# A change to a kernel

A Trainium2 kernel in raw Bass. Each change is traced through the code before it is run; then its result is given, and at the end why.

## The inputs

The reference program's inputs, by name, type and shape:

~~~text
x: float32 [8, 128, 256]
ctx_2048: float32 [8, 128, 256]
g_xattn: float32 [2]
g_ffn: float32 [2]
L0_xattn_ssm_kernel: float32 [16, 256]
L0_xattn_D: float32 [16]
L0_ffn_base_W: float32 [256, 256]
L0_ffn_router_W: float32 [32, 256]
L0_ffn_A: float32 [64, 256]
L0_ffn_B: float32 [256, 64]
L0_ffn_biases: float32 [64]
L1_xattn_wq: float32 [256, 256]
L1_xattn_bq: float32 [256]
L1_xattn_wkv: float32 [512, 256]
L1_xattn_bkv: float32 [512]
L1_xattn_wp: float32 [256, 256]
L1_xattn_bp: float32 [256]
L1_ffn_gate: float32 [8, 256]
L1_ffn_expert_bias: float32 [8]
L1_ffn_w1: float32 [8, 128, 256]
L1_ffn_w2: float32 [8, 256, 128]
L1_ffn_w3: float32 [8, 128, 256]
L1_ffn_shared_w1: float32 [128, 256]
L1_ffn_shared_w2: float32 [256, 128]
L1_ffn_shared_w3: float32 [128, 256]
~~~

## The kernel

This version passes the check below. Parts that the changes do not touch are left out, as marked.

~~~python
from contextlib import ExitStack
import concourse.bass as bass
from concourse import mybir
F32 = mybir.dt.float32
BF16 = mybir.dt.bfloat16
F16 = mybir.dt.float16
ALU = mybir.AluOpType
ACT = mybir.ActivationFunctionType
AX = mybir.AxisListType
P = 128
VW = 32
NB = 8
DM = 256
NH0, HD0 = 16, 8
NL = DM // P
NH1, HD1 = 16, 16
NR, RP, TOPK = 64, 2, 8
NE, HID = 8, 128
GT = 4
NG = NB // GT
EPS = 1e-5
QMAX = 127.0
SMIN = 1e-8
LORA = TOPK * 16.0 / TOPK
ROUND = 1.5 * 2.0 ** 23
HALF0 = 1536.0
ROUND_H = ROUND + 0x6600
GONE = -3.0e38
FULL = 3.0e38
NS = 14
RING = 6
XS = 8
BOTH = (3, 4, 5)
ROWS_AT = {1: (4, 5), 2: (6,), 3: (7,), 6: (8,), 7: (9,), 8: (10,), 9: (11, 12), 10: (13,), 11: (14,), 12: (15,)}
D_AT, BIAS_AT = 0, NH0
BV_AT = BIAS_AT + NR
BP_AT = BV_AT + DM
EB_AT = BP_AT + DM
G_AT = EB_AT + NE
ROWS = G_AT + 4
class Steps:
    def __init__(self, eng, sem):
        self.eng, self.sem, self.n = eng, sem, 0
    def mark(self, ins):
        ins.then_inc(self.sem, 1)
        self.n += 1
    def wait(self):
        self.eng.wait_ge(self.sem, self.n)
def build(nc, x, ctxr, kern, consts, rows, cols, wff, bt, wkv, wqp, gate, w1, w3, w2, sw1, sw3, sw2, out):
    with ExitStack() as ctx:
        def sb(name, shape, dt=F32):
            return ctx.enter_context(nc.sbuf_tensor(name, shape, dt))
        def sem(name):
            return ctx.enter_context(nc.semaphore(name))
        PS = ctx.enter_context(nc.psum_tensor("PS", [P, 8, 512], F32))
        X = sb("X", [P, NB, DM])
        CT = sb("CT", [P, NL, NB, P])
        T_R = sb("T_R", [P, NH0 * 2 * P])
# ... lines 59 to 61 left out
        WST = sb("WST", [P, 2, 2048])
        QT = sb("QT", [P, NL, NB, P])
        CON = sb("CON", [P, 2 * P + 2])
        ROW = sb("ROW", [P, ROWS])
        COL = sb("COL", [P, 4])
        WFF = sb("WFF", [P, NL, 352])
        BT = sb("BT", [NR, DM])
        WKV = sb("WKV", [P, NL, 2 * DM])
        WQP = sb("WQP", [P, 4, DM])
        IDB = sb("IDB", [P, P], BF16)
        IDH = sb("IDH", [P, P], F16)
        KP = sb("KP", [NH0, 384])
        lagged = nc.dram_tensor("lagged", [NH0, 384], F32).ap()
        TG = sb("TG", [P, 4])
        NMR = sb("NMR", [P, NB])
        MV = sb("MV", [P, NB, 2])
        ST6 = sb("ST6", [P, NB, 6])
        RS = sb("RS", [P, NB])
        LNV = sb("LNV", [P, NB])
        EPSC = sb("EPSC", [P, 1])
        HALFM = sb("HALFM", [P, 1])
        WS = sb("WS", [P, 4])
        WR = sb("WR", [P, 4])
        SWPB = sb("SWPB", [P, DM])
        BPG = sb("BPG", [P, DM])
        ONES = sb("ONES", [P, P])
        SM = sb("SM", [P, 512])
        I = CON[:, 0:P]
        T = T_R[:, :].rearrange("p (h c) -> p h c", h=NH0)
        J = CON[:, P:2 * P]
        KV = R1[:, 0:RING * 1024].rearrange("p (s c n) -> p s c n", s=RING, c=NL * NB)
        PR = R2[:, :].rearrange("p (c i h j) -> p c i h j", c=NL * NB, i=8, h=NH0)
        MASK = CON[:, 2 * P:2 * P + 2]
        def carve(region, at=0):
            at = [at]
            def take(n, dt=F32):
                a = at[0]
                words = n if dt is F32 else n // 2
                at[0] += words
                v = region[:, a:a + words]
                return v if dt is F32 else v.bitcast(dt)
            return take
        t = carve(T_R)
        FZ = t(2 * DM).rearrange("p (a d) -> p a d", a=2)
        FZT = t(2 * DM).rearrange("p (a k n) -> p a k n", a=2, k=NL)
        FE = t(2 * 32).rearrange("p (a n) -> p a n", a=2)
        FE1 = t(2 * 32).rearrange("p (a n) -> p a n", a=2)
        FS = t(2 * 32).rearrange("p (a n) -> p a n", a=2)
        FL = t(2 * NR).rearrange("p (a n) -> p a n", a=2)
        FR = t(2 * NR).rearrange("p (a n) -> p a n", a=2)
        FSP = t(2 * NR).rearrange("p (a n) -> p a n", a=2)
        FM8 = t(2 * 8).rearrange("p (a n) -> p a n", a=2)
        FSUM = t(2)
        FRS = t(2)
        FMG = t(2 * NR).rearrange("p (a n) -> p a n", a=2)
        FMT = t(2 * P).rearrange("p (a n) -> p a n", a=2)
        t = carve(R1)
        KT = t(NB * 2 * P).rearrange("p (c b m) -> p c b m", b=NB, c=2)
        V = t(NB * NH1 * VW).rearrange("p (b h d) -> p b h d", b=NB, h=NH1)
# ... lines 121 to 126 left out
        GW = t(NL * NE).rearrange("p (k n) -> p k n", k=NL)
        HST = t(512)
        XPB = t(NB * DM).rearrange("p (b d) -> p b d", b=NB)
        Z0 = XPB
        t = carve(R3)
        WQI = t(4 * DM, BF16).rearrange("p (w k n) -> p w k n", w=2, k=NL)
        WQT = t(4 * DM).rearrange("p (a n) -> p a n", a=4)
        WQB = t(4 * DM, BF16).rearrange("p (a n) -> p a n", a=4)
        DG = t(2 * P).rearrange("p (a n) -> p a n", a=2)
        t = carve(R2)
        AZ = t(2 * DM).rearrange("p (a d) -> p a d", a=2)
        AT_ = t(2 * DM).rearrange("p (a d) -> p a d", a=2)
        ATH = AT_[:, :, :].rearrange("p a d -> p (a d)").bitcast(F16).rearrange("p (a d w) -> p a d w", a=2, w=2)
        AQT = t(2 * DM, BF16).rearrange("p (a k n) -> p a k n", a=2, k=NL)
        AQH = t(2 * DM).rearrange("p (a c n) -> p a c n", a=2, c=2)
        O = t(2 * DM).rearrange("p (a d) -> p a d", a=2)
        OT_ = t(2 * DM).rearrange("p (a d) -> p a d", a=2)
        OTH = OT_[:, :, :].rearrange("p a d -> p (a d)").bitcast(F16).rearrange("p (a d w) -> p a d w", a=2, w=2)
        OQT = t(2 * DM, BF16).rearrange("p (a k n) -> p a k n", a=2, k=NL)
        KBD = t(2 * 4 * P).rearrange("p (a c s m) -> p a c s m", a=2, c=2, s=2)
        SS = t(2 * 16 * P).rearrange("p (a k m) -> p a k m", a=2, k=16)
        ET = t(2 * 16 * P).rearrange("p (a k n) -> p a k n", a=2, k=16)
# ... lines 149 to 151 left out
        Y = t(2 * DM).rearrange("p (a d) -> p a d", a=2)
        OTS = t(2 * 512).rearrange("p (a n) -> p a n", a=2)
        t = carve(R2)
        MX = QT[:, :, :, :].rearrange("p a b n -> p (a b n)").rearrange("p (b d) -> p b d", b=NB)
        s_at = carve(SS[:, :, :, :].rearrange("p a k m -> p (a k m)"))
        XB = s_at(XS * GT * DM, BF16).rearrange("p (a b d) -> p a b d", a=XS, b=GT)
        s_at = carve(ET[:, :, :, :].rearrange("p a k n -> p (a k n)"))
        XBT = s_at(XS * NL * 512, BF16).rearrange("p (a j k n) -> p a j k n", a=XS, j=GT, k=NL)
        t2 = carve(CT[:, :, :, :].rearrange("p a b n -> p (a b n)"))
        MZT = t2(NG * NL * 512).rearrange("p (g k n) -> p g k n", g=NG, k=NL)
        HS = t(2 * 512).rearrange("p (a n) -> p a n", a=2)
        HT = t(2 * 512, BF16).rearrange("p (a n) -> p a n", a=2)
        AM, AS, AR = SM[:, 0:8], SM[:, 8:16], SM[:, 16:24]
        OM, OS, OR = SM[:, 24:32], SM[:, 32:40], SM[:, 40:48]
        MX1 = SM[:, 48:48 + 32].rearrange("p (a k) -> p a k", a=2)
        RO = SM[:, 80:80 + 32].rearrange("p (a k) -> p a k", a=2)
        take = carve(SM, 112)
        GE, GE1, GS, GM = (take(GT * NE).rearrange("p (b n) -> p b n", b=GT) for _ in range(4))
        GR, GL = (take(GT * NS).rearrange("p (b n) -> p b n", b=GT) for _ in range(2))
        GG = take(NB * NE).rearrange("p (b n) -> p b n", b=NB)
        L = {n: sem("ld_" + n) for n in ("x0", "x1", "kern", "lag", "g", "ctx", "ctx1", "k0", "k1", "k2", "k3", "con", "row", "col", "wff", "bt", "wkv",
# ... lines 173 to 220 left out
        v_dg = sem("v_dg")
        a_ln, a_rs, a_z, a_zq = (sem(n) for n in (
            "a_ln",
            "a_rs",
            "a_z",
            "a_zq"))
        a_tr, a_zt, a_mm, a_q0, a_qt, a_q = (sem(n) for n in (
            "a_tr",
            "a_zt",
            "a_mm",
# ... lines 231 to 233 left out
        a_s0 = sem("a_s0")
        a_sa = sem("a_sa")
        a_s, a_mx, a_sub, a_et, a_ex, a_pv = (sem(n) for n in (
            "a_s",
            "a_mx",
            "a_sub",
            "a_et",
            "a_ex",
# ... lines 242 to 248 left out
            "o_mm",
            "o_y",
            "x3"))
        o_sc = sem("o_sc")
        a_zp = sem("a_zp")
        o_qp = sem("o_qp")
        y_d, x3_d = sem("y_d"), sem("x3_d")
        m_ln, m_rs, m_z, m_tr, m_zt, m_gl, m_ge, m_gt = (sem(n) for n in (
            "m_ln",
            "m_rs",
            "m_z",
            "m_tr",
            "m_zt",
# ... lines 262 to 275 left out
        PREP = 9
        NPR = 5
        PAIRS = 44
        FOLD0 = 2
        FOLD_H = 10
        FOLD1 = 4
        WARM = 26
        FRT = 8
        AZT = 4
        ONT = 5
        LATE = 3
        MGT = 2 * GT + 4
        block = ctx.enter_context(nc.Block())
        AB = NL * NB
        CTH = CT[:, :, :, :].rearrange("p a b n -> p (a b) n")
        QTH = QT[:, :, :, :].rearrange("p a b n -> p (a b) n")
        def q_bank(b):
            return PS[:, 4 + b // 2, DM * (b % 2):DM * (b % 2) + DM]
        def upper(eng, h, lo=0, hi=AB):
            k = CTH[:, lo:hi, HD0 * h:HD0 * h + HD0]
            return eng.tensor_tensor(KV[:, h % RING, lo:hi, 0:32].rearrange("p c (i j) -> p c i j", i=4),
                                     k[:, :, 0:4].unsqueeze(3).to_broadcast([P, hi - lo, 4, 8]),
                                     k.unsqueeze(2).to_broadcast([P, hi - lo, 4, 8]), ALU.mult)
        def middle(eng, h, lo=0, hi=AB):
            k = CTH[:, lo:hi, HD0 * h + 4:HD0 * h + 8]
            return eng.tensor_tensor(KV[:, h % RING, lo:hi, 32:40].rearrange("p c (i j) -> p c i j", i=2),
                                     k[:, :, 0:2].unsqueeze(3).to_broadcast([P, hi - lo, 2, 4]),
                                     k.unsqueeze(2).to_broadcast([P, hi - lo, 2, 4]), ALU.mult)
        def lower(eng, h, lo=0, hi=AB):
            k = CTH[:, lo:hi, HD0 * h + 6:HD0 * h + 8]
            return eng.tensor_tensor(KV[:, h % RING, lo:hi, 40:44].rearrange("p c (i j) -> p c i j", i=2),
                                     k.unsqueeze(3).to_broadcast([P, hi - lo, 2, 2]),
                                     k.unsqueeze(2).to_broadcast([P, hi - lo, 2, 2]), ALU.mult)
        def f_bank(b):
            return 5 if b == NB - 1 else 2 + b % 2
        def route_bank(b):
            return 5 if b == NB - 1 else 6 + b % 2
        def v_bank(b):
            return 5 if b < NB - 2 else 4
        def a_bank(b):
            return 4 if b < 2 else 6
        def o_bank(b):
            return 6 if b < NB - LATE else (b - NB + LATE) % 2
        def acc(g, j):
            return PS[:, ((0, 1), (6, 0))[g][j // 2], DM * (j % 2):DM * (j % 2) + DM]
        GE_AT = 4
        LOG = 512 - GT * NE
        TC = [0, 2, 4, 10, NH0]
        PLAIN = 2
        UNITS = NG * (NE + 1)
        HALF = DM
        def gates_done(g):
            return MGT * (g + 1) - g
        def roots(b):
            return b if b < GT else b - 1
        def expert(v):
            return v - v // (NE + 1) - 1
        def unit(u):
            return u + 1 + u // NE
        @block.sync
        def _(sp):
            def lags(n, src):
                lo, hi = TC[n], TC[n + 1]
                sp.dma_start(T[:, lo:hi, :], bass.AP(src.tensor, lo * 384, [[1, P], [384, hi - lo], [1, 2 * P]])
                             ).then_inc(L["k%d" % n], 16)
            def rows_in(n):
                sp.dma_start(X[:, GT * n:GT * n + GT, :], x[:, GT * n:GT * n + GT, :]).then_inc(L["x%d" % n], 16)
# ... lines 343 to 361 left out
            def store(b):
                sp.wait_ge(x4, b + 1)
                sp.dma_start(out[b], X[:, b, :]).then_inc(stored, 16)
# ... lines 365 to 379 left out
        def _(pool):
            nc.gpsimd.memset(ONES[:, :], 1.0).then_inc(ones_s, 1)
            nc.gpsimd.memset(HALFM[:, :], -0.5).then_inc(ones_s, 1)
            nc.gpsimd.memset(EPSC[:, :], EPS).then_inc(ones_s, 1)
            nc.gpsimd.memset(GL[:, :, :], FULL).then_inc(ones_s, 1)
            pool.wait_ge(L["kern"], 16)
            nc.gpsimd.tensor_tensor(KP[:, P - 1:P], KP[:, P - 1:P], KP[:, 383:384], ALU.add).then_inc(lag0, 1)
            pool.wait_ge(L["ctx"], 16)
            upper(nc.gpsimd, 1, 0, NB).then_inc(kv_p, 1)
            middle(nc.gpsimd, 1, 0, NB).then_inc(kv_p, 1)
            lower(nc.gpsimd, 1, 0, NB).then_inc(kv_p, 1)
            pool.wait_ge(L["ctx1"], 16)
            upper(nc.gpsimd, 1, NB, AB).then_inc(kv_p, 1)
            middle(nc.gpsimd, 1, NB, AB).then_inc(kv_p, 1)
            lower(nc.gpsimd, 1, NB, AB).then_inc(kv_p, 1)
            for h in range(2, NH0):
                if h >= RING:
                    pool.wait_ge(conv, h - RING + 1)
                if h == 3:
                    pool.wait_ge(nmr, 2)
                upper(nc.gpsimd, h).then_inc(kv_p, 1)
                middle(nc.gpsimd, h).then_inc(kv_p, 1)
                lower(nc.gpsimd, h).then_inc(kv_p, 1)
            def bias_values(b):
                pool.wait_ge(vev, min(b, NB - 2) + 1)
                v = V[:, b, :, 0:HD1]
                nc.gpsimd.tensor_tensor(v, v, ROW[:, BV_AT:BV_AT + DM].rearrange("p (h d) -> p h d", h=NH1), ALU.add
                                        ).then_inc(v_b, 1)
            def block_keys(b):
                if b == 0:
                    pool.wait_ge(kev, 2)
                if b == GT:
                    pool.wait_ge(kev, 2 * NG)
                if b == 2:
                    pool.wait_ge(a_s0, 2)
                elif b > 2:
                    pool.wait_ge(a_s, b - 2)
                for c in range(2):
                    nc.gpsimd.tensor_tensor(KBD[:, b % 2, c], KT[:, c, b, :].unsqueeze(1).to_broadcast([P, 2, P]),
                                            MASK.unsqueeze(2).to_broadcast([P, 2, P]), ALU.mult).then_inc(kbd, 1)
            def bias_rows(b):
                pool.wait_ge(x2, b + 1)
                nc.gpsimd.tensor_tensor(XPB[:, b, :], X[:, b, :], BPG[:, :], ALU.add).then_inc(xpb, 1)
            def rows(b):
                pool.wait_ge(a_rs, 2 * (b + 1))
                nc.gpsimd.tensor_scalar(NMR[:, b:b + 1], MV[:, b, 0:1], -1.0, None, ALU.mult).then_inc(a_zp, 1)
                pool.wait_ge(a_zq, b - 1)
                pool.wait_ge(a_zp, 2 * (b - GT) + 1)
                nc.gpsimd.tensor_scalar(AZ[:, b % 2, :], X[:, b, :], NMR[:, b:b + 1], RS[:, b:b + 1],
                                        ALU.add, ALU.mult).then_inc(a_zp, 1)
            def o_round(b):
                pool.wait_ge(o_n, ONT * (b + 1))
                if b >= 2:
                    pool.wait_ge(o_tr, b - 1)
                nc.gpsimd.tensor_scalar(OT_[:, b % 2, :], O[:, b % 2, :], OR[:, b:b + 1], ROUND_H,
                                        ALU.mult, ALU.add).then_inc(o_qp, 1)
            def finish(b):
                pool.wait_ge(o_y, b + 1)
                nc.gpsimd.tensor_tensor(Y[:, b % 2, :], Y[:, b % 2, :], SWPB[:, :], ALU.mult).then_inc(o_sc, 1)
                pool.wait_ge(o_sc, b + 1)
                nc.gpsimd.tensor_tensor(X[:, b, :], Y[:, b % 2, :], XPB[:, b, :], ALU.add).then_inc(x3, 1)
            def late_rstd(b):
                pool.wait_ge(m_ln, 2 * (b + 1))
                nc.gpsimd.tensor_scalar(LNV[:, b:b + 1], MV[:, b, 1:2], EPS, None, ALU.add).then_inc(m_rp, 1)
                pool.wait_ge(m_rp, 2 * roots(b) + 1)
                nc.gpsimd.tensor_tensor(RS[:, b:b + 1], LNV[:, b:b + 1], HALFM[:, 0:1], ALU.pow).then_inc(m_rp, 1)
            def expert_rows(u):
                g, e = divmod(u, NE)
                pool.wait_ge(m_gt, gates_done(g))
                if u == 0:
                    pool.wait_ge(a_et, 4 * NB)
                if u >= XS:
                    pool.wait_ge(e_td[u % XS], 16 * (u // XS))
                for j in range(2):
                    b = GT * g + j
                    nc.gpsimd.tensor_scalar(XB[:, u % XS, j, :], MX[:, b, :], GG[:, b, e:e + 1], 1.0,
                                            ALU.mult, ALU.mult).then_inc(e_xb, 1)
            def fold_sums(b, lo, hi):
                pool.wait_ge(prod, NPR * hi)
                pair = PR[:, :, :, :, :].rearrange("p (a b) i h j -> p b a i (h j)", a=NL)[:, b]
                at = slice(HD0 * lo, HD0 * hi)
                nc.gpsimd.tensor_tensor(pair[:, :, 0:4, at], pair[:, :, 0:4, at], pair[:, :, 4:8, at], ALU.add
                                        ).then_inc(fold, 1)
            def fold_again(b):
                pool.wait_ge(fold, NB - FOLD0 + b - FOLD0 + 1)
                pair = PR[:, :, :, :, :].rearrange("p (a b) i h j -> p b a i (h j)", a=NL)[:, b]
                nc.gpsimd.tensor_tensor(pair[:, :, 0:2], pair[:, :, 0:2], pair[:, :, 2:4], ALU.add
                                        ).then_inc(fold_more, 1)
            for b in range(FOLD0, NB):
                fold_sums(b, 0, FOLD_H)
            for b in range(FOLD0, NB):
# ... lines 471 to 473 left out
                if b == FOLD0 + 3:
                    pool.wait_ge(conv, NH0)
                    nc.gpsimd.memset(V[:, :, :, 16:17], 1.0).then_inc(v_ones, 1)
                    nc.gpsimd.memset(V[:, :, :, 17:VW], 0.0).then_inc(v_ones, 1)
            fold_again(FOLD1)
            fold_again(FOLD1 + 1)
# ... lines 480 to 499 left out
                    rows(b + 1)
                if b >= 6:
                    finish(b - 6)
                bias_rows(b)
                if b >= 4:
                    o_round(b - 4)
            for b in (1, 2):
                late_rstd(b)
                finish(b + 1)
                o_round(b + 3)
            finish(NB - LATE - 1)
            late_rstd(GT)
            expert_rows(0)
# ... lines 513 to 522 left out
        def _(act):
# ... lines 524 to 530 left out
            def rstd(sem_in, count, lo, hi, done, base):
                act.wait_ge(sem_in, count)
                nc.scalar.activation(LNV[:, lo:hi], MV[:, lo:hi, 1:2].rearrange("p a b -> p (a b)"), ACT.Ln,
                                     bias=EPSC[:, 0:1]).then_inc(done, 1)
                act.wait_ge(done, base + 1)
                nc.scalar.activation(RS[:, lo:hi], LNV[:, lo:hi], ACT.Exp, scale=-0.5).then_inc(done, 1)
# ... lines 537 to 575 left out
            def keys_out(u):
                g, c = divmod(u, 2)
                act.wait_ge(ktr, u + 1)
                nc.scalar.activation(KT[:, c, GT * g:GT * g + GT, :],
                                     PS[:, 4, :].rearrange("p (b m) -> p b m", b=GT),
                                     ACT.Identity, bias=COL[:, 2 + c:3 + c]).then_inc(kev, 1)
            def values_out(b):
                if b == 0:
                    act.wait_ge(v_ones, 2)
                act.wait_ge(vtr, b + 1)
                if b == NB - 2:
                    nc.scalar.copy(V[:, b:NB, :, 0:HD1],
                                   PS[:, v_bank(b), :].rearrange("p (b h d) -> p b h d", b=2, h=NH1)).then_inc(vev, 1)
                    return
                nc.scalar.copy(V[:, b, :, 0:HD1], PS[:, v_bank(b), 0:DM].rearrange("p (h d) -> p h d", h=NH1)
                               ).then_inc(vev, 1)
            def f_rstd(b):
                rstd(f_ln, 2 * (b + 1), b, b + 1, f_rs, 2 * b)
            def f_evac(b):
                act.wait_ge(f_tr, b + 1)
                nc.scalar.copy(FZT[:, b % 2, :, :],
                               PS[:, f_bank(b), 0:DM].rearrange("p (k n) -> p k n", k=NL)
                               ).then_inc(f_zt, 1)
            def f_exp(b):
                act.wait_ge(f_mm, b + 1)
                nc.scalar.activation(FE[:, b % 2, :], PS[:, route_bank(b), 0:32], ACT.Exp, scale=-1.0
                                     ).then_inc(f_ex, 1)
            def f_mev(b):
                act.wait_ge(f_mt, b + 1)
                nc.scalar.activation(FMT[0:NR, b % 2, :], PS[0:NR, f_bank(b), 0:P], ACT.Copy, scale=LORA
                                     ).then_inc(f_me, 1)
            def a_rstd(b):
                rstd(a_ln, 2 * (b + 1), b, b + 1, a_rs, 2 * b)
            def a_zq_(b):
                act.wait_ge(a_z, AZT * (b + 1) - max(0, b + 1 - GT))
                if b >= 2:
                    act.wait_ge(a_tr, b - 1)
                nc.scalar.activation(AT_[:, b % 2, :], AZ[:, b % 2, :], ACT.Copy, bias=ROUND_H, scale=AR[:, b:b + 1]
                                     ).then_inc(a_zq, 1)
            def a_zt_(b):
                act.wait_ge(a_tr, b + 1)
                nc.scalar.activation(AQT[:, b % 2, :, :],
                                     PS[:, a_bank(b), 0:P].bitcast(F16).rearrange("p (k n) -> p k n", k=NL),
                                     ACT.Copy, bias=-HALF0).then_inc(a_zt, 1)
            def a_q0_(b):
                act.wait_ge(a_mm, b + 1)
                nc.scalar.activation(Q0[:, b % 2, :], PS[:, a_bank(b), P:P + DM], ACT.Copy, scale=AS[:, b:b + 1]
                                     ).then_inc(a_q0, 1)
            def a_q_(b):
                act.wait_ge(a_qt, b + 1)
                for c in range(2):
                    nc.scalar.activation(AQH[:, b % 2, c, :], PS[:, a_bank(b), P * c:P * c + P], ACT.Identity,
                                         bias=COL[:, c:c + 1], scale=WS[:, c:c + 1]).then_inc(a_q, 1)
            def a_last_subtract(b):
                act.wait_ge(a_mx, 2 * b + 2)
                if b >= 2:
                    act.wait_ge(a_et, 4 * (b - 1))
                for j in range(4):
                    h = 12 + j
                    nc.scalar.activation(SS[:, b % 2, h, :], PS[:, 3, P * j:P * j + P], ACT.Identity,
                                         bias=MX1[:, b % 2, h:h + 1]).then_inc(a_sa, 1)
            def a_exp(b, k):
                act.wait_ge(a_et, 4 * b + k + 1)
                nc.scalar.activation(ET[:, b % 2, 4 * k:4 * k + 4, :],
                                     PS[:, 4 + k % 2, :].rearrange("p (h n) -> p h n", h=4), ACT.Exp
                                     ).then_inc(a_ex, 1)
            def o_pe_(b):
                act.wait_ge(a_pv, b + 1)
                nc.scalar.copy(OTS[:, b % 2, :], PS[:, 7, :]).then_inc(o_pe, 1)
            def o_q_(b):
                act.wait_ge(o_n, ONT * (b + 1))
                if b >= 2:
                    act.wait_ge(o_tr, b - 1)
                nc.scalar.activation(OT_[:, b % 2, :], O[:, b % 2, :], ACT.Copy, bias=ROUND_H, scale=OR[:, b:b + 1]
                                     ).then_inc(o_q, 1)
            def o_y_(b):
                act.wait_ge(o_mm, b + 1)
                if b >= 2:
                    act.wait_ge(x3, b - 1)
                nc.scalar.activation(Y[:, b % 2, :], PS[:, o_bank(b), P:P + DM], ACT.Copy, scale=OS[:, b:b + 1]
                                     ).then_inc(o_y, 1)
            def o_ev_(b):
                act.wait_ge(o_tr, b + 1)
                nc.scalar.activation(OQT[:, b % 2, :, :],
                                     PS[:, o_bank(b), 0:P].bitcast(F16).rearrange("p (k n) -> p k n", k=NL),
                                     ACT.Copy, bias=-HALF0).then_inc(o_ev, 1)
            def m_rstd(b):
                rstd(m_ln, 2 * (b + 1), b, b + 1, m_rs, 0)
            def m_zt_(b):
                act.wait_ge(m_tr, b + 1)
                nc.scalar.copy(MZT[:, b // GT, :, P * (b % GT):P * (b % GT) + P],
                               PS[:, 6, 0:DM].rearrange("p (k n) -> p k n", k=NL)).then_inc(m_zt, 1)
            def m_ge_(g):
                act.wait_ge(m_gl, g + 1)
                if g >= 1:
                    act.wait_ge(m_gt, gates_done(g - 1))
                logits = PS[:, 6, LOG:LOG + GT * NE].rearrange("p (b n) -> p b n", b=GT)
                if g == 0:
                    nc.scalar.activation(GE[:, :, :], logits, ACT.Exp, scale=-1.0).then_inc(m_ge, 1)
                else:
                    nc.scalar.activation(GE[:, :, :], logits, ACT.Tanh, scale=0.5).then_inc(m_ge, 1)
            for s in range(NB + 3):
# ... lines 678 to 702 left out
                if 5 <= s <= 6:
                    a_zq_(s - 5)
                if s == NB:
                    a_zq_(2)
            a_rstd(3)
            a_rstd(4)
            for s in range(NB):
                if s + 2 < NB:
                    a_zt_(s + 2)
                if s == 0:
                    a_last_subtract(0)
                    values_out(NB - 2)
                if s >= 1:
                    a_exp(s - 1, 0)
                if s + 2 < NB:
                    a_q0_(s + 2)
                if s >= 1:
                    a_exp(s - 1, 1)
                if s >= 1:
                    a_last_subtract(s)
                if s + 2 < NB:
                    a_q_(s + 2)
                if 1 <= s < NB - 4:
                    a_rstd(s + 4)
                if s >= 1:
                    a_exp(s - 1, 2)
                    a_exp(s - 1, 3)
                if s >= 3:
                    o_ev_(s - 3)
                if s + 3 < NB:
                    a_zq_(s + 3)
                if s == NB - 1:
                    m_rstd(NB - 5)
                if s >= 3:
                    o_y_(s - 3)
                if s >= 1:
                    o_pe_(s - 1)
# ... lines 740 to 754 left out
            def silu(v):
                act.wait_ge(e_h, 2 * v + 1)
                if v >= 2:
                    act.wait_ge(e_ht, v - 1)
                nc.scalar.activation(HS[:, v % 2, :], PS[:, 2 + 2 * (v % 2), :], ACT.Silu).then_inc(e_si, 1)
# ... lines 760 to 793 left out
        def _(dve):
            V_ = nc.vector
            st = Steps(dve, ln0)
            def toeplitz(h):
                if h in TC:
                    dve.wait_ge(L["k%d" % TC.index(h)], 16)
                V_.scalar_tensor_tensor(T[:, h, 0:P], J, ROW[:, D_AT + h:D_AT + h + 1], T[:, h, 0:P],
                                        ALU.mult, ALU.add).then_inc(toep, 1)
            def q_out(b):
                dve.wait_ge(qtr, b + 2 - b % 2)
                V_.tensor_scalar(QT[:, :, b, :], q_bank(b).rearrange("p (a n) -> p a n", a=NL),
                                 TG[:, 0:1], None, ALU.mult).then_inc(qt, 1)
            def units_of(h):
# ... lines 807 to 811 left out
                C = PS[:, at:at + 2, :].rearrange("p a (b c) -> p (a b) c", b=NB)
                q = QTH[:, :, HD0 * h:HD0 * h + HD0]
                CU = C[:, :, 0:32].rearrange("p c (i j) -> p c i j", i=4)
                CM = C[:, :, 32:40].rearrange("p c (i j) -> p c i j", i=2)
# ... lines 816 to 826 left out
            def stats(n):
                dve.wait_ge(L["x%d" % n], 16)
                for b in range(GT * n, GT * n + GT):
                    st.mark(V_.bn_stats(ST6[:, b, :], X[:, b, :]))
                st.wait()
                for b in range(GT * n, GT * n + GT):
                    st.mark(V_.bn_aggr(MV[:, b, :], ST6[:, b, :]))
            def shifts(n):
                dve.wait_ge(rstd0, 2 * n + 2)
                half = slice(GT * n, GT * n + GT)
                V_.scalar_tensor_tensor(NMR[:, half], MV[:, half, 0:1].rearrange("p a b -> p (a b)"), -1.0,
                                        RS[:, half], ALU.mult, ALU.mult).then_inc(nmr, 1)
# ... lines 839 to 865 left out
            def scales(c):
                pr.wait()
                pr.mark(V_.tensor_scalar(WS[:, c:c + 1], WR[:, c:c + 1], 1.0 / QMAX, SMIN, ALU.mult, ALU.max))
                pr.wait()
                pr.mark(V_.reciprocal(WR[:, c:c + 1], WS[:, c:c + 1]))
# ... lines 871 to 879 left out
            def f_x1(b):
                dve.wait_ge(isum, b + 1)
                V_.tensor_tensor(X[:, b, :], X[:, b, :], PS[:, b % 2, 0:DM], ALU.add).then_inc(x1, 1)
            def f_stats(b, k):
                if k == 0:
                    dve.wait_ge(x1, b + 1)
                    s_ln.mark(V_.bn_stats(ST6[:, b, :], X[:, b, :]))
                else:
                    s_ln.wait()
                    s_ln.mark(V_.bn_aggr(MV[:, b, :], ST6[:, b, :]))
            def f_rows(b):
                dve.wait_ge(f_rs, 2 * (b + 1))
                if b >= 2:
                    dve.wait_ge(f_tr, b - 1)
                V_.tensor_scalar(FZ[:, b % 2, :], X[:, b, :], MV[:, b, 0:1], RS[:, b:b + 1], ALU.subtract, ALU.mult
                                 ).then_inc(f_z, 1)
# ... lines 896 to 921 left out
            def f_out(b):
                dve.wait_ge(f_lo, b + 1)
                V_.scalar_tensor_tensor(X[:, b, :], PS[:, 6 + b % 2, 96:352], TG[:, 2:3], X[:, b, :], ALU.mult,
                                        ALU.add).then_inc(x2, 1)
            s_al, s_az, s_on = Steps(dve, a_ln), Steps(dve, a_z), Steps(dve, o_n)
            def a_stats(b, k):
                if k == 0:
                    dve.wait_ge(x2, b + 1)
                    s_al.mark(V_.bn_stats(ST6[:, b, :], X[:, b, :]))
                else:
                    s_al.wait()
                    s_al.mark(V_.bn_aggr(MV[:, b, :], ST6[:, b, :]))
            def a_quant(b, k):
# ... lines 935 to 938 left out
                elif k == 0:
                    dve.wait_ge(a_rs, 2 * (b + 1))
                    if b >= 2:
                        dve.wait_ge(a_zq, b - 1)
                    s.mark(V_.tensor_scalar(AZ[:, a, :], X[:, b, :], MV[:, b, 0:1], RS[:, b:b + 1],
                                            ALU.subtract, ALU.mult))
                elif k == 1:
                    if b >= GT:
                        dve.wait_ge(a_zp, 2 * (b - GT + 1))
                    s.mark(V_.tensor_reduce(AM[:, b:b + 1], AZ[:, a, :], AX.X, ALU.max, apply_absolute_value=True))
                elif k == 2:
                    s.mark(V_.tensor_scalar(AS[:, b:b + 1], AM[:, b:b + 1], 1.0 / QMAX, SMIN, ALU.mult, ALU.max))
                else:
                    s.mark(V_.reciprocal(AR[:, b:b + 1], AS[:, b:b + 1]))
            S4 = PS[:, 0:4, :].rearrange("p g (k m) -> p (g k) m", k=4)
            def a_max(b, c):
                if b == 0:
                    dve.wait_ge(a_s0, c + 1)
                else:
                    dve.wait_ge(a_s, b)
                V_.tensor_reduce(MX1[:, b % 2, 8 * c:8 * c + 8], S4[:, 8 * c:8 * c + 8, :], AX.X, ALU.max, negate=True
                                 ).then_inc(a_mx, 1)
            def a_subtract(b, c):
                a, ks = b % 2, slice(8 * c, (8, 12)[c])
                dve.wait_ge(a_mx, 2 * b + c + 1)
                if b >= 2:
                    dve.wait_ge(a_et, 4 * (b - 2) + 2 * c + 2)
                n = (8, 4)[c]
                V_.tensor_tensor(SS[:, a, ks, :], S4[:, ks, :], MX1[:, a, ks].unsqueeze(2).to_broadcast([P, n, P]),
                                 ALU.add).then_inc(a_sub, 1)
            def o_norm(b, k):
                a, s = b % 2, s_on
                o = PS[:, 7, :].rearrange("p (h d) -> p h d", h=NH1)
                s.wait()
                if k == 0:
                    dve.wait_ge(o_nt, b + 1)
                    s.mark(V_.reciprocal(RO[:, a, :], o[:, :, 16:17].rearrange("p h d -> p (h d)")))
                elif k == 1:
                    if b >= 2:
                        dve.wait_ge(o_qp, b - 1)
                    s.mark(V_.tensor_tensor(O[:, a, :].rearrange("p (h d) -> p h d", h=NH1), o[:, :, 0:16],
                                            RO[:, a, :].unsqueeze(2).to_broadcast([P, NH1, HD1]), ALU.mult))
                elif k == 2:
                    s.mark(V_.tensor_reduce(OM[:, b:b + 1], O[:, a, :], AX.X, ALU.max, apply_absolute_value=True))
                elif k == 3:
                    s.mark(V_.tensor_scalar(OS[:, b:b + 1], OM[:, b:b + 1], 1.0 / QMAX, SMIN, ALU.mult, ALU.max))
                else:
                    s.mark(V_.reciprocal(OR[:, b:b + 1], OS[:, b:b + 1]))
            s_ml, s_mg = Steps(dve, m_ln), Steps(dve, m_gt)
            def m_stats(b, k):
                if k == 0:
                    if b < NB - LATE:
                        dve.wait_ge(x3, b + 1)
                    else:
                        dve.wait_ge(x3_d, b - (NB - LATE) + 1)
                    s_ml.mark(V_.bn_stats(ST6[:, b, :], X[:, b, :]))
                else:
                    s_ml.wait()
                    s_ml.mark(V_.bn_aggr(MV[:, b, :], ST6[:, b, :]))
            def m_rows(b):
                if b == GT - 1:
                    dve.wait_ge(m_rs, 2)
                else:
                    dve.wait_ge(m_rp, 2 * (roots(b) + 1))
                V_.tensor_scalar(MX[:, b, :], X[:, b, :], MV[:, b, 0:1], RS[:, b:b + 1], ALU.subtract, ALU.mult
                                 ).then_inc(m_z, 1)
# ... lines 1005 to 1111 left out
            def scaled(b):
                dve.wait_ge(o_mm, b + 1)
                if b < NB - 1:
                    dve.wait_ge(x3, b - 1)
                else:
                    dve.wait_ge(x3_d, 1)
                V_.scalar_tensor_tensor(Y[:, b % 2, :], PS[:, o_bank(b), P:P + DM], OS[:, b:b + 1], SWPB[:, :],
                                        ALU.mult, ALU.mult).then_inc(y_d, 1)
            def finish(b):
                dve.wait_ge(xpb, b + 1)
                dve.wait_ge(y_d, b - (NB - LATE) + 1)
                V_.tensor_tensor(X[:, b, :], Y[:, b % 2, :], XPB[:, b, :], ALU.add).then_inc(x3_d, 1)
            def third_rows(u):
                g, e = divmod(u, NE)
                b = GT * g + 2
                dve.wait_ge(m_gt, gates_done(g))
                if u == 0:
                    dve.wait_ge(a_et, 4 * NB)
                if u >= XS:
                    dve.wait_ge(e_td[u % XS], 16 * (u // XS))
                V_.tensor_scalar(XB[:, u % XS, 2, :], MX[:, b, :], GG[:, b, e:e + 1], 1.0, ALU.mult, ALU.mult
                                 ).then_inc(e_xd, 1)
            def product(v):
                dve.wait_ge(e_h, 2 * v + 2)
                dve.wait_ge(e_si, v + 1)
                if v >= 2:
                    dve.wait_ge(e_acc, v - 1)
                dst = HT[:, v % 2, :] if v % (NE + 1) >= 1 else HST
                V_.tensor_tensor(dst, HS[:, v % 2, :], PS[:, 3 + 2 * (v % 2), :], ALU.mult).then_inc(e_ht, 1)
# ... lines 1141 to 1176 left out
            for v in range(2, UNITS):
# ... lines 1178 to 1204 left out
                if v == NE + 1:
                    g = 0
                    dve.wait_ge(e_acc, NE + 1)
                    for j in range(GT):
                        b = GT * g + j
                        V_.scalar_tensor_tensor(X[:, b, :], acc(g, j),
                                                TG[:, 3:4], X[:, b, :], ALU.mult, ALU.add).then_inc(x4, 1)
        @block.tensor
        def _(pe):
            M = nc.tensor.matmul
            TR = nc.tensor.transpose
            def warm():
                M(PS[:, 3, 0:P], ONES[:, :], ONES[:, :], start=True, stop=True)
            def q_transposes(bs):
                for b in bs:
                    pe.wait_ge(z0, b + 1)
                    for a in range(NL):
                        ins = TR(q_bank(b)[:, P * a:P * a + P], Z0[:, b, P * a:P * a + P], I)
                    ins.then_inc(qtr, 1)
                    if b < GT:
                        warm()
# ... lines 1226 to 1256 left out
            def keys(u, k):
                g, c = divmod(u, 2)
                if k == 0:
                    if u >= 1:
                        pe.wait_ge(kev, u)
                    else:
                        pe.wait_ge(prod, NPR * NH0)
                ins = M(PS[:, 4, :], WKV[:, k, P * c:P * c + P],
                        CT[:, k, GT * g:GT * g + GT, :], start=(k == 0), stop=(k == NL - 1))
                if k == NL - 1:
                    ins.then_inc(ktr, 1)
            def values(b, k):
                if k == 0 and 1 <= b < NB - 2:
                    pe.wait_ge(vev, b)
                if k == 0 and b == NB - 2:
                    pe.wait_ge(a_q, 4)
                at = DM if b == NB - 1 else 0
                ins = M(PS[:, v_bank(b), at:at + DM], CT[:, k, b, :], WKV[:, k, DM:2 * DM], start=(k == 0), stop=(k == NL - 1))
                if k == NL - 1 and b != NB - 2:
                    ins.then_inc(vtr, 1)
# ... lines 1277 to 1307 left out
            def f_transpose(b):
                pe.wait_ge(f_z, b + 1)
                if 2 <= b < NB - 1:
                    pe.wait_ge(f_me, b - 1)
                if b == NB - 1:
                    pe.wait_ge(vev, NB - 2)
                for k in range(NL):
                    ins = TR(PS[:, f_bank(b), P * k:P * k + P], FZ[:, b % 2, P * k:P * k + P], I)
                ins.then_inc(f_tr, 1)
# ... lines 1317 to 1334 left out
            def f_base(b):
                pe.wait_ge(x2, b - 1)
                for k in range(NL):
                    M(PS[:, 6 + b % 2, 96:352], FZT[:, b % 2, k, :], WFF[:, k, 96:352],
                      start=(k == 0), stop=(k == NL - 1))
            def f_mid_t(b):
                pe.wait_ge(f_rt, FRT * (b + 1))
                TR(PS[0:NR, f_bank(b), 0:P], FMG[:, b % 2, :], I).then_inc(f_mt, 1)
            def f_lora(b):
                pe.wait_ge(f_me, b + 1)
                M(PS[:, 6 + b % 2, 96:352], FMT[0:NR, b % 2, :], BT[:, :], start=False, stop=True,
                  skip_group_check=True).then_inc(f_lo, 1)
            pe.wait_ge(L["wff"], 16)
            pe.wait_ge(L["bt"], 16)
            def chain_free(s):
                if s >= 6:
                    pe.wait_ge(m_zt, s - 5)
                elif s >= 4:
                    pe.wait_ge(o_y, s - 3)
                elif s >= 1:
                    pe.wait_ge(a_q, 2 * (s + 2))
                elif s == 0:
                    pe.wait_ge(x2, NB - 1)
                elif s == -1:
                    pe.wait_ge(a_q, 2)
                else:
                    pe.wait_ge(kev, 2 * NG)
            def a_transpose(b):
                pe.wait_ge(a_zq, b + 1)
                chain_free(b - 2)
                for k in range(NL):
                    at = 64 * k
                    ins = TR(PS[:, a_bank(b), at:at + 64].bitcast(F16), ATH[:, b % 2, P * k:P * k + P, 0], IDH[:, :])
                ins.then_inc(a_tr, 1)
            def a_project(b):
                pe.wait_ge(a_zt, b + 1)
                for k in range(NL):
                    ins = M(PS[:, a_bank(b), P:P + DM], AQT[:, b % 2, k, :], WQI[:, 0, k, :], start=(k == 0),
                            stop=(k == NL - 1))
                ins.then_inc(a_mm, 1)
            def a_q_transpose(b):
                pe.wait_ge(a_q0, b + 1)
                for c in range(2):
                    ins = TR(PS[:, a_bank(b), P * c:P * c + P], Q0[:, b % 2, P * c:P * c + P], I)
                ins.then_inc(a_qt, 1)
            def first_scores(half):
                pe.wait_ge(a_q, 2)
                pe.wait_ge(kbd, 2)
                pe.wait_ge(x1, NB)
                if half == 1:
                    pe.wait_ge(f_me, NB - 1)
                for c in range(2):
                    for r in (2 * half, 2 * half + 1):
                        rows = slice(VW * r, VW * r + VW)
                        ins = M(PS[:, r, 2 * P * c:2 * P * c + 2 * P], AQH[rows, 0, c, :],
                                KBD[rows, 0, c].rearrange("p s m -> p (s m)"), start=True, stop=True)
                ins.then_inc(a_s0, 1)
            def a_scores(b):
                pe.wait_ge(a_q, 2 * (b + 1))
                pe.wait_ge(kbd, 2 * (b + 1))
                pe.wait_ge(a_sub, 2 * b)
                pe.wait_ge(a_sa, 4 * b)
                for c in range(2):
                    for r in range(4):
                        rows = slice(VW * r, VW * r + VW)
                        ins = M(PS[:, r, 2 * P * c:2 * P * c + 2 * P], AQH[rows, b % 2, c, :],
                                KBD[rows, b % 2, c].rearrange("p s m -> p (s m)"), start=True, stop=True)
                ins.then_inc(a_s, 1)
            def a_turn(b, k):
                if k < 3:
                    pe.wait_ge(a_sub, 2 * b + k // 2 + 1)
                else:
                    pe.wait_ge(a_sa, 4 * (b + 1))
                if b == 0:
                    pe.wait_ge(*((vev, NB - 1), (f_me, NB))[k % 2])
                if 4 * b + k >= 2:
                    pe.wait_ge(a_ex, 4 * b + k - 1)
                for h in range(4):
                    ins = TR(PS[:, 4 + k % 2, P * h:P * h + P], SS[:, b % 2, 4 * k + h, :], I)
                ins.then_inc(a_et, 1)
            def place(h):
                return 4 * (h % 8 // 2) + 2 * (h // 8) + h % 2
            def a_values(b, k):
                if b >= 1 and k == 0:
                    pe.wait_ge(o_n, ONT * (b - 1) + 2)
                elif k == 0:
                    pe.wait_ge(x2, NB)
                pe.wait_ge(a_ex, 4 * b + 2 * (k % 2) + 2)
                pe.wait_ge(v_b, b + 1)
                for n in range(4):
                    ins = M(PS[VW * n:VW * n + VW, 7, P * k:P * k + P], V[:, b, 4 * k + n, :],
                            ET[:, b % 2, place(4 * k + n), :], start=True, stop=True)
                if k == 3:
                    ins.then_inc(a_pv, 1)
            def o_rows(b):
                pe.wait_ge(o_pe, b + 1)
                for k in range(4):
                    ins = TR(PS[:, 7, P * k:P * k + P], OTS[:, b % 2, P * k:P * k + P], I)
                ins.then_inc(o_nt, 1)
            def o_transpose(b):
# ... lines 1435 to 1442 left out
                elif b < NB - 1:
                    pe.wait_ge(a_sub, 2 * NB - 1)
                else:
                    pe.wait_ge(y_d, 1)
# ... lines 1447 to 1450 left out
            def o_project(b):
                pe.wait_ge(o_ev, b + 1)
                for k in range(NL):
                    ins = M(PS[:, o_bank(b), P:P + DM], OQT[:, b % 2, k, :], WQI[:, 1, k, :], start=(k == 0),
                            stop=(k == NL - 1))
                ins.then_inc(o_mm, 1)
# ... lines 1457 to 1494 left out
            def m_transpose(b):
                pe.wait_ge(m_z, b + 1)
                if b < NB - 5:
                    pe.wait_ge(o_y, b + 3)
                elif b == GT:
                    pe.wait_ge(m_ge, 1)
                else:
                    pe.wait_ge(m_zt, b)
                for k in range(NL):
                    ins = TR(PS[:, 6, P * k:P * k + P], MX[:, b, P * k:P * k + P], I)
                ins.then_inc(m_tr, 1)
            def m_logits(g, lo, hi):
                if g == 0:
                    pe.wait_ge(L["gate"], 16)
                pe.wait_ge(m_zt, GT * g + hi)
                for j in range(lo, hi):
                    for k in range(NL):
                        at = LOG + NE * j
                        ins = M(PS[:, 6, at:at + NE], MZT[:, g, k, P * j:P * j + P], GW[:, k, :],
                                start=(k == 0), stop=(k == NL - 1))
                if hi == GT:
                    ins.then_inc(m_gl, 1)
            for s in range(NB):
                if s >= 1:
                    a_turn(s - 1, 0)
                if s + 2 < NB:
                    a_transpose(s + 2)
# ... lines 1522 to 1530 left out
                if s >= 1:
                    a_turn(s - 1, 1)
                if s + 2 < NB:
                    a_q_transpose(s + 2)
                if s >= 1:
                    a_turn(s - 1, 2)
                    a_turn(s - 1, 3)
                if s >= 1 and s + 1 < NB:
                    a_scores(s + 1)
                if s == NB - 1:
                    m_logits(0, 0, 2)
                if s >= 3:
                    o_transpose(s - 3)
                if s >= 1:
                    a_values(s - 1, 0)
                    a_values(s - 1, 2)
# ... lines 1547 to 1553 left out
            def e_hidden(v, n):
                g, e = divmod(v, NE + 1)
                if e >= 1 and n == 0:
                    pe.wait_ge(e_td[expert(v) % XS], 16 * (expert(v) // XS + 1))
                if v >= 2:
                    pe.wait_ge((e_si, e_ht)[n], v - 1)
                elif n == 0 and v == 0:
                    pe.wait_ge(a_sub, 2 * NB)
                    pe.wait_ge(a_sa, 4 * NB)
                elif n == 0:
                    pe.wait_ge(a_ex, 4 * NB)
                w, sw = ((W1, SW1), (W3, SW3))[n]
                for k in range(NL):
                    lhs = w[:, k, e - 1, :] if e >= 1 else sw[:, k, :]
                    rhs = XBT[:, expert(v) % XS, :, k, :] if e >= 1 else MZT[:, g, k, :]
# ... lines 1569 to 1592 left out
            for name in ("sw1", "sw3", "sw2"):
                pe.wait_ge(L[name], 16)
            a_turn(NB - 1, 0)
            a_turn(NB - 1, 1)
            o_rows(NB - 2)
            m_transpose(NB - 5)
# ... lines 1599 to 1627 left out
_OUT = ((8, 128, 256), "float32")
def kernel(**inputs):
# ... lines 1630 to 1632 left out
    def chunks(w):
        return np.ascontiguousarray(w.reshape(-1, P, w.shape[-1]).transpose(1, 0, 2))
# ... lines 1635 to 1665 left out
    args = [nc.dram_tensor(k, v.shape, mybir.dt.from_np(v.dtype), kind="ExternalInput").ap() for k, v in a.items()]
    y = nc.dram_tensor("y", _OUT[0], F32, kind="ExternalOutput").ap()
# ... lines 1668 to 1671 left out
~~~

## The check

Each version is built for the chip and then run in the instruction-level simulator with its race detector on. The run must end, and the outputs must be finite and agree with the reference within bounds. A version can fail by a data race, a semaphore race, a deadlock, NaN or inf, wrong values, a read of memory that it has not written, or a refusal by the build. The simulator fills memory that was never written with NaN and refuses most reads of bytes that still belong to an earlier tile.

## Change 1, to the kernel above

~~~diff
--- before.py
+++ after.py
@@ -252,6 +252,7 @@
         o_sc = sem("o_sc")
         a_zp = sem("a_zp")
         o_qp = sem("o_qp")
+        a_zqp = sem("a_zqp")
         y_d, x3_d = sem("y_d"), sem("x3_d")
         m_ln, m_rs, m_z, m_tr, m_zt, m_gl, m_ge, m_gt = (sem(n) for n in (
             "m_ln",
@@ -285,6 +286,8 @@
         ONT = 5
         LATE = 3
         MGT = 2 * GT + 4
+        SUB = 10
+        NSA = NH1 - SUB
         block = ctx.enter_context(nc.Block())
         AB = NL * NB
         CTH = CT[:, :, :, :].rearrange("p a b n -> p (a b) n")
@@ -423,10 +426,18 @@
             def rows(b):
                 pool.wait_ge(a_rs, 2 * (b + 1))
                 nc.gpsimd.tensor_scalar(NMR[:, b:b + 1], MV[:, b, 0:1], -1.0, None, ALU.mult).then_inc(a_zp, 1)
-                pool.wait_ge(a_zq, b - 1)
+                if b < GT + 2:
+                    pool.wait_ge(a_zq, b - 1)
+                else:
+                    pool.wait_ge(a_zqp, b - GT - 1)
                 pool.wait_ge(a_zp, 2 * (b - GT) + 1)
                 nc.gpsimd.tensor_scalar(AZ[:, b % 2, :], X[:, b, :], NMR[:, b:b + 1], RS[:, b:b + 1],
                                         ALU.add, ALU.mult).then_inc(a_zp, 1)
+            def a_round(b):
+                pool.wait_ge(a_z, AZT * (b + 1) - (b + 1 - GT))
+                pool.wait_ge(a_tr, b - 1)
+                nc.gpsimd.tensor_scalar(AT_[:, b % 2, :], AZ[:, b % 2, :], AR[:, b:b + 1], ROUND_H,
+                                        ALU.mult, ALU.add).then_inc(a_zqp, 1)
             def o_round(b):
                 pool.wait_ge(o_n, ONT * (b + 1))
                 if b >= 2:
@@ -503,6 +514,8 @@
                 bias_rows(b)
                 if b >= 4:
                     o_round(b - 4)
+                if 3 <= b < NB - 1:
+                    a_round(b + 1)
             for b in (1, 2):
                 late_rstd(b)
                 finish(b + 1)
@@ -607,7 +620,7 @@
             def a_rstd(b):
                 rstd(a_ln, 2 * (b + 1), b, b + 1, a_rs, 2 * b)
             def a_zq_(b):
-                act.wait_ge(a_z, AZT * (b + 1) - max(0, b + 1 - GT))
+                act.wait_ge(a_z, AZT * (b + 1))
                 if b >= 2:
                     act.wait_ge(a_tr, b - 1)
                 nc.scalar.activation(AT_[:, b % 2, :], AZ[:, b % 2, :], ACT.Copy, bias=ROUND_H, scale=AR[:, b:b + 1]
@@ -630,9 +643,11 @@
                 act.wait_ge(a_mx, 2 * b + 2)
                 if b >= 2:
                     act.wait_ge(a_et, 4 * (b - 1))
-                for j in range(4):
-                    h = 12 + j
-                    nc.scalar.activation(SS[:, b % 2, h, :], PS[:, 3, P * j:P * j + P], ACT.Identity,
+                for h in (*range(12, NH1), *range(SUB, 12)):
+                    j = h % 4
+                    if h == SUB:
+                        act.wait_ge(a_sub, 2 * b + 2)
+                    nc.scalar.activation(SS[:, b % 2, h, :], PS[:, h // 4, P * j:P * j + P], ACT.Identity,
                                          bias=MX1[:, b % 2, h:h + 1]).then_inc(a_sa, 1)
             def a_exp(b, k):
                 act.wait_ge(a_et, 4 * b + k + 1)
@@ -714,12 +729,11 @@
                     values_out(NB - 2)
                 if s >= 1:
                     a_exp(s - 1, 0)
+                    a_last_subtract(s)
                 if s + 2 < NB:
                     a_q0_(s + 2)
                 if s >= 1:
                     a_exp(s - 1, 1)
-                if s >= 1:
-                    a_last_subtract(s)
                 if s + 2 < NB:
                     a_q_(s + 2)
                 if 1 <= s < NB - 4:
@@ -729,8 +743,8 @@
                     a_exp(s - 1, 3)
                 if s >= 3:
                     o_ev_(s - 3)
-                if s + 3 < NB:
-                    a_zq_(s + 3)
+                if s == 0:
+                    a_zq_(GT - 1)
                 if s == NB - 1:
                     m_rstd(NB - 5)
                 if s >= 3:
@@ -959,11 +973,11 @@
                 V_.tensor_reduce(MX1[:, b % 2, 8 * c:8 * c + 8], S4[:, 8 * c:8 * c + 8, :], AX.X, ALU.max, negate=True
                                  ).then_inc(a_mx, 1)
             def a_subtract(b, c):
-                a, ks = b % 2, slice(8 * c, (8, 12)[c])
+                a, ks = b % 2, slice(8 * c, (8, SUB)[c])
                 dve.wait_ge(a_mx, 2 * b + c + 1)
                 if b >= 2:
                     dve.wait_ge(a_et, 4 * (b - 2) + 2 * c + 2)
-                n = (8, 4)[c]
+                n = (8, SUB - 8)[c]
                 V_.tensor_tensor(SS[:, a, ks, :], S4[:, ks, :], MX1[:, a, ks].unsqueeze(2).to_broadcast([P, n, P]),
                                  ALU.add).then_inc(a_sub, 1)
             def o_norm(b, k):
@@ -1360,7 +1374,10 @@
                 else:
                     pe.wait_ge(kev, 2 * NG)
             def a_transpose(b):
-                pe.wait_ge(a_zq, b + 1)
+                if b < GT:
+                    pe.wait_ge(a_zq, b + 1)
+                else:
+                    pe.wait_ge(a_zqp, b - GT + 1)
                 chain_free(b - 2)
                 for k in range(NL):
                     at = 64 * k
@@ -1393,7 +1410,7 @@
                 pe.wait_ge(a_q, 2 * (b + 1))
                 pe.wait_ge(kbd, 2 * (b + 1))
                 pe.wait_ge(a_sub, 2 * b)
-                pe.wait_ge(a_sa, 4 * b)
+                pe.wait_ge(a_sa, NSA * b)
                 for c in range(2):
                     for r in range(4):
                         rows = slice(VW * r, VW * r + VW)
@@ -1403,8 +1420,8 @@
             def a_turn(b, k):
                 if k < 3:
                     pe.wait_ge(a_sub, 2 * b + k // 2 + 1)
-                else:
-                    pe.wait_ge(a_sa, 4 * (b + 1))
+                if k >= 2:
+                    pe.wait_ge(a_sa, NSA * b + (NSA, 4)[k - 2])
                 if b == 0:
                     pe.wait_ge(*((vev, NB - 1), (f_me, NB))[k % 2])
                 if 4 * b + k >= 2:
@@ -1534,9 +1551,10 @@
                     a_q_transpose(s + 2)
                 if s >= 1:
                     a_turn(s - 1, 2)
-                    a_turn(s - 1, 3)
                 if s >= 1 and s + 1 < NB:
                     a_scores(s + 1)
+                if s >= 1:
+                    a_turn(s - 1, 3)
                 if s == NB - 1:
                     m_logits(0, 0, 2)
                 if s >= 3:
@@ -1559,7 +1577,7 @@
                     pe.wait_ge((e_si, e_ht)[n], v - 1)
                 elif n == 0 and v == 0:
                     pe.wait_ge(a_sub, 2 * NB)
-                    pe.wait_ge(a_sa, 4 * NB)
+                    pe.wait_ge(a_sa, NSA * NB)
                 elif n == 0:
                     pe.wait_ge(a_ex, 4 * NB)
                 w, sw = ((W1, SW1), (W3, SW3))[n]
~~~

### Trace

1. Hunks, in order.
   - New semaphore `a_zqp`; constants `SUB = 10`, `NSA = 6`.
   - Pool `rows`: for b of 6 and up, waits on `a_zqp` rather than `a_zq`. New Pool `a_round(b)`: reads AZ and AR, writes AT_, increments `a_zqp`. It is called for blocks 4 to 7.
   - ACT `a_zq_`: wait simplified, now called only for b up to 3.
   - `a_last_subtract`: heads 12..15, then 10, 11 (PSUM banks 3, then 2), six `a_sa` per block; moved before `a_q0_`.
   - DVE `a_subtract(b,1)`: heads 8, 9 only.
   - PE: `a_transpose`, `a_scores`, `a_turn` and `e_hidden` waits; `a_turn(s-1,3)` moved after `a_scores(s+1)`.

2. `a_zq` and `a_zqp` totals. `a_zq_` runs for 0, 1, 2 and, at s=0, `GT - 1` = 3, so `a_zq` ends at 4. Printed waiters: `rows(4)` asks 3, `rows(5)` asks 4, DVE `a_quant` k=0 asks b-1 for b below 4, `a_transpose(3)` asks 4. All are reachable. `a_zqp` reaches 4; `rows(6)` asks 1, `rows(7)` asks 2, `a_transpose(4..7)` asks 1..4.

3. The `a_z` counts. Blocks 0..3 mark four each, 16. Blocks 4..7 lose k=0 to Pool, three each: 19, 22, 25, 28. `AZT*(b+1) - (b+1-GT)` gives 19 at b=4 and 28 at b=7. The dropped `max(0, ...)` was zero for b up to 3. Part of `a_quant` is left out; the old formula shows the same counts.

4. AZ and AT_ slots. Does `rows(6)` overwrite AZ slot 0 while `a_round(4)` reads it? It waits `a_zqp` 1, that read's completion. `a_round(4)` waits for `a_z` 19, so the DVE reduction of block 4 is finished too. `rows(7)` asks 2, which is `a_round(5)`.
   AT_: `a_round(4)` waits `a_tr` 3, so `a_transpose(2)` has read slot 0 and, through its own `a_zq` wait, ACT's write came earlier. `a_round(7)` waits `a_tr` 6, transpose 5. `a_round(b)` reads what Pool's `rows(b)` wrote; order runs through `a_zp`, the DVE reduce and `a_z`, a real completion wait. The Trainium skill on GPSIMD warns that consecutive Pool instructions are not a barrier; that wait supplies one.

5. Legality and values. `a_round` has the form of `o_round`: an SBUF input, a `[P,1]` fp32 pointer, an immediate, `mult` then `add`, an SBUF output. No PSUM operand reaches Pool. The low half of each word is still what `ATH[..., 0]` transposes. A two-rounding multiply-add may flip a near-tie by one quantum, the same arithmetic already used for O.

6. Bank 6 without ACT's ordering. `a_transpose(4)` formerly followed an ACT instruction; does anything in bank 6 now lose its guard? `chain_free(2)` asks `a_q` 8, the last read of block 3. `chain_free(3)` asks 10. `chain_free(4)` asks `o_y` 1: ACT reads bank 6 for `o_y_(0)` after `a_q_(5)` and `o_ev_(0)` in step 3 of its FIFO, so all earlier readers are covered. `chain_free(5)` asks `o_y` 2. The guards stand without `a_zq`.

7. PSUM banks 2 and 3. After `a_mx` 2b+2, DVE reads banks 0, 1 then bank 2 (heads 8, 9); ACT reads bank 3 for heads 12..15. Heads 10, 11 lie in bank 2: `if h == SUB: act.wait_ge(a_sub, 2 * b + 2)` comes before h=10, and that count is DVE's last read of bank 2. There is no ACT/DVE overlap in a bank.

8. `a_sa` counts. Order per block: 12, 13, 14, 15, 10, 11. `a_turn(b,3)` needs the first four: 6b+4. `a_turn(b,2)` needs heads 8..11: `a_sub` 2b+2 and 6b+6. For b=0: 6 and 4; b=7: 48 and 46. `k - 2` indexes only for k of 2 or 3. `a_scores(b)` asks 6b, every read of block b-1. `e_hidden` asks 48 with `a_sub` 16 before banks 2 and 3 are reused.

9. SS and MX1 reuse. ACT writes SS heads 10, 11 of slot b%2 after `a_et` 4(b-1), all turns of b-2, including the moved k=3. `a_max(b)` overwrites MX1 after `a_s` b, whose scores waited `a_sa` 6b, so ACT's bias reads of b-2 are over. XB over SS waits `a_et` 32.

10. Moved `a_turn(s-1,3)`. It reads SS and writes bank 5 after `a_ex` 4(s-1)+2; `a_scores(s+1)` touches banks 0..3. The `a_et` order k=0..3 is kept, so `a_exp` counts hold.

11. Deadlock among PE, ACT and DVE, s=3. ACT: `a_exp(2,0)` needs turn (2,0), first in PE's step. Then `a_last_subtract(3)` needs `a_mx` 8, `a_sub` 8 and `a_et` 8: scores 3 were issued in PE step 2 and turn (1,3) right after them. Turn (1,3) needs `a_exp(1,1)`, in ACT step 2 after `a_last_subtract(2)`; that needs only scores 2. So the chain goes backward. `a_q0_(5)` follows, then PE's `a_q_transpose(5)`, turn (2,2), scores 4, turn (2,3). Scores 4 already needed `a_sub` 8 and all of `a_sa` for block 3.
    At s=0, `a_last_subtract(0)` now also needs `a_sub` 2, from subtracts with no `a_et` wait. At s=7, turn (6,3) depends on `a_sub` 16, from scores 7 in step 6. DVE's interleaving with `o_norm` and the m-stage is left out and cannot be checked.

12. Deadlock through Pool. Iteration 3: `a_round(4)` needs `a_z` 19 and `a_tr` 3, with `rows(4)` before it; PE wants it in step 2. Iteration 4: `o_round(0)` first needs `o_norm(0)`. The printed tail `o_rows(NB - 2)` continues a step loop that implies `o_rows(0)` in step 2, while `a_transpose(5)` is in step 3. Iteration 6: `finish(0)` needs `o_y_(0)` of step 3 and `o_round(2)` the rows of step 4; `a_transpose(7)` is in step 5. Each need precedes its user. The position of `block_keys` is left out; `a_round` is the last call of an iteration.

13. HS lies over AZ and AT_ (first 1024 words of R2). ACT's `silu(0)` waits `e_h`, signalled by PE after `a_transpose(7)`, which waited `a_zqp` 4. PE matmuls complete in program order per the Trainium skill on TensorE, so Pool's last write and PE's read are over.

14. Weighing. No fault follows from printed lines. The riskiest new access is ACT's read of bank 2 for heads 10, 11, closed by the `a_sub` 2b+2 wait; next is Pool's write of AT_, closed by `a_tr` b-1. The remaining risk is a cycle through unprinted DVE or Pool order. The forecast is a pass.

Verdict before the run: it passes the check (chance of passing: 84 in 100).

### Result

The version passed the check. It also gave the right result on a Trainium2 chip.

## Why change 1 passed

A near version failed with a data race:

~~~text
PsumBankConflict: PSUM bank conflict (core 0): Activation READ(PS) and the earlier DVE READ(PS) both use PSUM bank 2, partitions 0-31, and nothing orders them: the earlier instruction is DVE instruction #251 and engine Activation is only synchronized with DVE instructions through #249.
Prior Instruction I-1498 : DVE TensorTensor wait:S[a_mx]>=2 out=[dt.float32@R2_set+5120:[[16384, 128], [1, 256]]] in=[dt.float32@PS_set+1024:[[4096, 128], [1, 256]], dt.float32@SM_set+56:[[512, 128], [1, 2], [0, 128]]] op=AluOpType.add  update:S[a_sub]++1
[cut]
~~~

From that version to this one:

~~~diff
--- before.py
+++ after.py
@@ -644,6 +644,8 @@
                 if b >= 2:
                     act.wait_ge(a_et, 4 * (b - 1))
-                for h in range(SUB, NH1):
+                for h in (*range(12, NH1), *range(SUB, 12)):
                     j = h % 4
+                    if h == SUB:
+                        act.wait_ge(a_sub, 2 * b + 2)
                     nc.scalar.activation(SS[:, b % 2, h, :], PS[:, h // 4, P * j:P * j + P], ACT.Identity,
                                          bias=MX1[:, b % 2, h:h + 1]).then_inc(a_sa, 1)
@@ -1420,5 +1422,5 @@
                     pe.wait_ge(a_sub, 2 * b + k // 2 + 1)
                 if k >= 2:
-                    pe.wait_ge(a_sa, NSA * b + (NSA - 4, NSA)[k - 2])
+                    pe.wait_ge(a_sa, NSA * b + (NSA, 4)[k - 2])
                 if b == 0:
                     pe.wait_ge(*((vev, NB - 1), (f_me, NB))[k % 2])
~~~

The tightest place is PSUM bank 2, which DVE and ACT now share within one block. `a_subtract(b, 1)` takes `slice(8 * c, (8, SUB)[c])`, heads 8 and 9, and ACT takes heads 10 and 11 from `PS[:, h // 4, ...]`, the same bank. The rule is in the PSUM page of the Trainium skill: two reads by different engines in one bank and quadrant collide even at disjoint columns, and the message applies it.

The line that holds is `act.wait_ge(a_sub, 2 * b + 2)` before h = 10. That count is DVE's second subtract of block b. ACT meanwhile works in bank 3.

The near version ran `range(SUB, NH1)`, so head 10 came first, after `a_mx` alone. The message names DVE #251, a TensorTensor over 256 columns at `PS_set+1024` waiting `a_mx` 2: heads 8 and 9 of block 0. ACT was synchronized only through #249. The ACT read is likely head 10; the message does not print it.

For the new order 12, 13, 14, 15, 10, 11 the `a_sa` counts that name each turn's last write are `(NSA, 4)`: four increments for turn 3, all six for turn 2. By `a_sa` alone, the old `(NSA - 4, NSA)` would have let turn 2 go after heads 12 and 13, before 10 and 11 were written (not run); turn 2's `a_ex` wait for `a_exp(b, 0)`, which ACT issues after all six, would still have held it.

The trace in hindsight. The forecast was right. Step 7 decided it, naming bank 2 and the `a_sub` 2b+2 wait; step 8's counts (6 and 4, 48 and 46) recount correctly.

Step 11 is false in "that needs only scores 2": `a_last_subtract(2)` also waits `a_et` 4, which is turn (0,3), issued in PE step 1 after scores 2. The chain still runs backward.

Steps 2, 3, 11, 12 and 13 lean partly on left-out lines: `a_quant`, the DVE and Pool interleaving, the place of `o_rows` and `e_hidden`. The pass settles step 12's and 14's doubt about a cycle for the simulated run, and the chip run gave the right result. Step 5's rounding doubt did not exceed the check's bounds.

To carry over. When work on score tiles moves from DVE to ACT at a split inside a PSUM bank, check that ACT waits for DVE's last read of that bank, and that each reader's semaphore count follows the new issue order.
